# A change to a kernel

A Trainium2 kernel in Tile. Each change is traced through the code before it is run; then its result is given, and at the end why.

## The reference

~~~python
import numpy as np
import jax
import jax.numpy as jnp
def _softmax(x, axis=-1):
    return jax.nn.softmax(x, axis=axis)
def _gelu(x):
    return jax.nn.gelu(x, approximate=True)
def _silu(x):
    return jax.nn.silu(x)
def _sigmoid(x):
    return jax.nn.sigmoid(x)
def _layernorm(x, axis=-1, eps=1e-05):
    m = jnp.mean(x, axis=axis, keepdims=True)
    v = jnp.var(x, axis=axis, keepdims=True)
    return (x - m) / jnp.sqrt(v + eps)
def _scatter_add(tgt, idx, src, axis=0):
    return tgt.at[idx].add(src)
def _segment_sum(src, seg, n):
    return jax.ops.segment_sum(src, seg, n)
kernel_name = 'mk_prb_d1_jaxref_r4_9d34b8'
def setup_inputs(seed: int=0):
    np.random.seed(seed)
    _w = jnp.asarray
    def _L0_attn_setup():
        import jax, jax.numpy as jnp
        import numpy as np
        B, L, C, H, W = (4, 1024, 256, 16, 128)
        D = C // H
        STRIDE = W // 2
        def _local_attention(x, w_qkv, b_qkv, w_out, b_out):
            b, l, c = x.shape
            pad = -l % W
            x = jnp.pad(x, ((0, 0), (0, pad), (0, 0)))
            lp = l + pad
            qkv = (x @ w_qkv + b_qkv).reshape(b, lp, 3, H, D).transpose(2, 0, 3, 1, 4)
            q, k, v = (qkv[0], qkv[1], qkv[2])
            nw = (lp - W) // STRIDE + 1
            idx = jnp.arange(nw)[:, None] * STRIDE + jnp.arange(W)[None, :]
            qw = q[:, :, idx, :]
            kw = k[:, :, idx, :]
            vw = v[:, :, idx, :]
            scores = jnp.einsum('bhnqd,bhnkd->bhnqk', qw, kw) / jnp.sqrt(jnp.float32(D))
            probs = jax.nn.softmax(scores, axis=-1)
            ow = jnp.einsum('bhnqk,bhnkd->bhnqd', probs, vw)
            o = ow.transpose(0, 2, 3, 1, 4).reshape(b, nw * W, c)
            o = o @ w_out + b_out
            return o[:, :l, :]
        key = jax.random.key(seed)
        k0, k1, k2 = jax.random.split(key, 3)
        s = 0.02
        return {'x': jax.random.normal(k0, (B, L, C), jnp.float32), 'w_qkv': jax.random.normal(k1, (C, 3 * C), jnp.float32) * s, 'b_qkv': jnp.zeros((3 * C,), jnp.float32), 'w_out': jax.random.normal(k2, (C, C), jnp.float32) * s, 'b_out': jnp.zeros((C,), jnp.float32)}
    _L0_attn_in = _L0_attn_setup()
    def _L0_ffn_setup():
        import jax, jax.numpy as jnp
        import numpy as np
        TOP_K = 2
        key = jax.random.key(seed)
        k1, k2, k3, k4 = jax.random.split(key, 4)
        B, T, D, H, E = (2, 512, 256, 512, 8)
        x = jax.random.normal(k1, (B, T, D), dtype=jnp.float32)
        w12 = jax.random.normal(k2, (E, 2 * H, D), dtype=jnp.float32) * D ** (-0.5)
        w3 = jax.random.normal(k3, (E, D, H), dtype=jnp.float32) * H ** (-0.5)
        gate_w = jax.random.normal(k4, (E, D), dtype=jnp.float32) * D ** (-0.5)
        return {'x': x, 'w12': w12, 'w3': w3, 'gate_w': gate_w}
    _L0_ffn_in = _L0_ffn_setup()
    _d = {'L0_attn_x': _L0_attn_in['x'], 'L0_attn_w_qkv': _L0_attn_in['w_qkv'], 'L0_attn_b_qkv': _L0_attn_in['b_qkv'], 'L0_attn_w_out': _L0_attn_in['w_out'], 'L0_attn_b_out': _L0_attn_in['b_out'], 'L0_ffn_w12': _L0_ffn_in['w12'], 'L0_ffn_w3': _L0_ffn_in['w3'], 'L0_ffn_gate_w': _L0_ffn_in['gate_w']}
    _x0 = _d['L0_attn_x']
    _d['L0_attn_x'] = jax.random.normal(jax.random.fold_in(jax.random.key(seed), 1), (8, 512, 256), dtype=_x0.dtype)
    del _x0
    return _d
def reference(L0_attn_x, L0_attn_w_qkv, L0_attn_b_qkv, L0_attn_w_out, L0_attn_b_out, L0_ffn_w12, L0_ffn_w3, L0_ffn_gate_w):
    def _L0_attn_ref(x, w_qkv, b_qkv, w_out, b_out):
        import jax, jax.numpy as jnp
        import numpy as np
        B, L, C, H, W = (4, 1024, 256, 16, 128)
        D = C // H
        STRIDE = W // 2
        def _local_attention(x, w_qkv, b_qkv, w_out, b_out):
            b, l, c = x.shape
            pad = -l % W
            x = jnp.pad(x, ((0, 0), (0, pad), (0, 0)))
            lp = l + pad
            qkv = (x @ w_qkv + b_qkv).reshape(b, lp, 3, H, D).transpose(2, 0, 3, 1, 4)
            q, k, v = (qkv[0], qkv[1], qkv[2])
            nw = (lp - W) // STRIDE + 1
            idx = jnp.arange(nw)[:, None] * STRIDE + jnp.arange(W)[None, :]
            qw = q[:, :, idx, :]
            kw = k[:, :, idx, :]
            vw = v[:, :, idx, :]
            scores = jnp.einsum('bhnqd,bhnkd->bhnqk', qw, kw) / jnp.sqrt(jnp.float32(D))
            probs = jax.nn.softmax(scores, axis=-1)
            ow = jnp.einsum('bhnqk,bhnkd->bhnqd', probs, vw)
            o = ow.transpose(0, 2, 3, 1, 4).reshape(b, nw * W, c)
            o = o @ w_out + b_out
            return o[:, :l, :]
        return _local_attention(x, w_qkv, b_qkv, w_out, b_out)
    def _L0_ffn_ref(x, w12, w3, gate_w):
        import jax, jax.numpy as jnp
        import numpy as np
        TOP_K = 2
        E = gate_w.shape[0]
        H = w3.shape[-1]
        scores = jnp.einsum('btd,ed->bte', x, gate_w)
        topk_scores, topk_idx = jax.lax.top_k(scores, TOP_K)
        topk_probs = jax.nn.softmax(topk_scores, axis=-1)
        total_probs = jnp.sum(jax.nn.one_hot(topk_idx, E, dtype=topk_probs.dtype) * topk_probs[..., None], axis=-2)
        h12 = jnp.einsum('btd,ehd->bteh', x, w12)
        h1, h2 = (h12[..., :H], h12[..., H:])
        hidden = jax.nn.silu(h1) * h2
        expert_out = jnp.einsum('bteh,edh->bted', hidden, w3)
        y = jnp.sum(total_probs[..., None] * expert_out, axis=-2)
        return y
    x = L0_attn_x
    xn = _layernorm(x, axis=-1)
    x = x + _L0_attn_ref(xn, L0_attn_w_qkv, L0_attn_b_qkv, L0_attn_w_out, L0_attn_b_out) + _L0_ffn_ref(xn, L0_ffn_w12, L0_ffn_w3, L0_ffn_gate_w)
    return x
_drawn_inputs = setup_inputs
def setup_inputs(seed=0):
    import zlib
    import numpy as np
    out = dict(_drawn_inputs(seed))
    spreads = {'L0_attn_b_qkv': (0.0, 0.285), 'L0_attn_b_out': (0.0, 0.1)}
    factors = {'L0_attn_w_qkv': 7.014}
    for name, (base, spread) in spreads.items():
        noise = np.random.default_rng([zlib.crc32(name.encode()), seed]).standard_normal(out[name].shape)
        drawn = base * np.exp(spread * noise) if base else spread * noise
        out[name] = jnp.asarray(drawn.astype(out[name].dtype))
    for name, factor in factors.items():
        out[name] = (out[name] * factor).astype(out[name].dtype)
    return out
~~~

## The kernel

This version passes the check below. Parts that the changes do not touch are left out, as marked.

~~~python
from contextlib import ExitStack
import concourse.bass as bass
import concourse.tile as tile
from concourse import mybir
from concourse.masks import make_identity
from concourse._compat import with_exitstack
F32 = mybir.dt.float32
I32 = mybir.dt.int32
AF = mybir.ActivationFunctionType
ALU = mybir.AluOpType
AX = mybir.AxisListType
PSUM = bass.MemoryType.PSUM
DRAM = bass.MemoryType.DRAM
PE = mybir.EngineType.PE
SP = mybir.EngineType.SP
P = 128
B, L, C = 8, 512, 256
HEADS, D = 16, 16
W, STRIDE = 128, 64
NWIN = L // W
LQ = (NWIN - 1) * STRIDE + W
E, FF = 8, 512
KC = C // P
FC = FF // P
NT = L // P
HP = 32
NJ = P // HP
NG = HEADS // NJ
ND = NG // 2
VW = 18
NPAIR = HEADS // 2
VBUFS = 2
EPS = 1e-5
MASKED = -1e38
TT = B * NT
SLOTS = 2 * TT + E - 1
W3AT = KC * 2 * FF
EW = W3AT + FC * C
ROW = C + 4
GROUPS = ((0, 2), (2, 5), (5, 8))
TG = 3 * NT
SCAN = 8
REGION = B * L + P
SPARE = E * REGION
BEYOND = 1e6
FIRST, SECOND = (-(-(2 * b * L - E * (P - 1)) // P) for _, b in GROUPS[:2])
EARLY = 8
TILE_US = 5.5
REST = 1
@with_exitstack
def tile_attn_moe_block(
    ctx: ExitStack,
    tc: tile.TileContext,
    x: bass.AP,
# ... lines 55 to 64 left out
):
    nc = tc.nc
    const = ctx.enter_context(tc.tile_pool(name="const", bufs=1))
    res = ctx.enter_context(tc.tile_pool(name="res", bufs=1))
    small = ctx.enter_context(tc.tile_pool(name="small", bufs=2))
    k5 = ctx.enter_context(tc.tile_pool(name="k5", bufs=4))
    we = ctx.enter_context(tc.tile_pool(name="we", bufs=3))
    k2 = ctx.enter_context(tc.tile_pool(name="k2", bufs=12))
    k1 = ctx.enter_context(tc.tile_pool(name="k1", bufs=12))
    ps_s = ctx.enter_context(tc.tile_pool(name="ps_s", bufs=4, space=PSUM))
    ps_h = ctx.enter_context(tc.tile_pool(name="ps_h", bufs=2, space=PSUM))
    ps_m = ctx.enter_context(tc.tile_pool(name="ps_m", bufs=1, space=PSUM))
    ps_t = ctx.enter_context(tc.tile_pool(name="ps_t", bufs=1, space=PSUM))
    dram = ctx.enter_context(tc.tile_pool(name="dram", bufs=1, space=DRAM))
    xg = dram.tile([SPARE + P, ROW], F32, name="xg")
    sums = out.rearrange("b l c -> (b l) c")
    row_all = res.tile([P, TT, ROW], F32, name="row_all")
    xnT = [res.tile([P, KC, L], F32, tag=f"xnT{b}", name=f"xnT{b}") for b in range(B)]
    def load(b, t0, t1):
        nc.sync.dma_start(
            out=row_all[:, b * NT + t0 : b * NT + t1, :C],
            in_=x[b, t0 * P : t1 * P].rearrange("(t p) c -> p t c", p=P),
        )
    for b in range(2):
        for t in range(0, NT, 2):
            load(b, t, t + 2)
    wqk_in = we.tile([P, EW], F32, tag="we", name="wqk_in")[:, : KC * 2 * NG * P]
# ... lines 92 to 95 left out
    for b in range(2, B):
        load(b, 0, NT)
    wv_in = k5.tile([P, KC, HEADS, VW], F32, tag="k5", name="wv_in")
    nc.sync.dma_start(
# ... lines 100 to 102 left out
    eps = const.tile([P, 1], F32, name="eps")
    nc.gpsimd.memset(eps, EPS)
    gw = const.tile([P, KC, P], F32, name="gw")
# ... lines 106 to 109 left out
    bqk = const.tile([P, 2 * NG], F32, name="bqk")
    nc.scalar.dma_start(out=bqk, in_=b_qk)
    bv_in = k5.tile([P, HEADS * VW], F32, tag="k5", name="bv_in")
    nc.sync.dma_start(out=bv_in, in_=b_v.partition_broadcast(P))
    wo = const.tile([P, KC, C], F32, name="wo")
# ... lines 115 to 119 left out
    bo = const.tile([P, C], F32, name="bo")
    nc.sync.dma_start(out=bo, in_=b_out.partition_broadcast(P))
    added = [
        nc.sync.dma_start(
            out=sums.rearrange("(p r) c -> p (r c)", p=P),
# ... lines 125 to 127 left out
    ident = const.tile([P, P], F32, name="ident")
# ... lines 129 to 135 left out
    order = const.tile([P, E], F32, name="order")
    for e in range(E):
        nc.gpsimd.memset(order[:, e : e + 1], float(e - E))
    region = const.tile([P, E], F32, name="region")
    for e in range(E):
        nc.gpsimd.memset(region[:, e : e + 1], float(e * REGION))
    afteri = const.tile([P, E], I32, name="afteri")
    nc.gpsimd.iota(afteri, pattern=[[REGION, E]], base=0, channel_multiplier=1)
    after = const.tile([P, E], F32, name="after")
    nc.gpsimd.tensor_copy(after, afteri)
    ones = const.tile([P, P], F32, name="ones")
    nc.gpsimd.memset(ones, 1.0)
    earlier = const.tile([P, P], F32, name="earlier")
# ... lines 149 to 157 left out
    none = const.tile([P, E, ROW], F32, name="none")
    nc.vector.memset(none, 0.0)
    nc.gpsimd.iota(
        none[:, 0, C : C + 1].bitcast(I32), pattern=[[0, 1]], base=0, channel_multiplier=1
    )
    nc.scalar.dma_start(out=xg[SPARE:], in_=none[:, 0, :])
    pairi = const.tile([P, 2], I32, name="pairi")
    nc.gpsimd.iota(pairi, pattern=[[P, 2]], base=0, channel_multiplier=1)
    pair = const.tile([P, 2], F32, name="pair")
    nc.gpsimd.tensor_copy(pair, pairi)
    placei = k2.tile([P, P], I32, tag="k2", name="placei")
    nc.gpsimd.iota(placei, pattern=[[1, P]], base=1, channel_multiplier=0)
    places = const.tile([P, P], F32, name="places")
    nc.gpsimd.tensor_copy(places, placei)
    counti = const.tile([P, SLOTS], I32, name="counti")
    nc.gpsimd.iota(counti, pattern=[[1, SLOTS]], base=0, channel_multiplier=0)
    count = const.tile([P, SLOTS], F32, name="count")
    nc.gpsimd.tensor_copy(count, counti)
    scan = []
    for i in range(2):
        t = const.tile([P, SCAN + 1 + TG, E], F32, tag=f"scan{i}", name=f"scan{i}")
        nc.gpsimd.memset(t[:, : SCAN + 1, :], 0.0)
        scan.append(t)
    tiles = []
    shift = const.tile([P, E], F32, name="shift")
    nc.gpsimd.memset(shift, BEYOND)
    for i in range(2):
        t = const.tile([P, E + E], F32, tag=f"tiles{i}", name=f"tiles{i}")
        nc.gpsimd.memset(t[:, :E], 0.0)
        tiles.append(t)
    mpads = []
    for i in range(2):
        mpad = const.tile([P, NG, P], F32, tag=f"mpad{i}", name=f"mpad{i}")
        nc.gpsimd.memset(mpad, 0.0)
        mpads.append(mpad)
    vs = []
    for i in range(VBUFS):
        v = const.tile([P, NPAIR, 2 * HP], F32, tag=f"v{i}", name=f"v{i}")
        nc.gpsimd.memset(v, 0.0)
        vs.append(v)
    half = const.tile([P, 2 * HP], F32, name="half")
    nc.gpsimd.memset(half, 0.0)
    nc.gpsimd.memset(half[:, :D], 1.0)
    nc.gpsimd.memset(half[:, HP + D :], 1.0)
    wqk = const.tile([P, KC, 2, ND, P], F32, name="wqk")
# ... lines 203 to 210 left out
    own = const.tile([P, 2], F32, name="own")
    halves = ident.rearrange("p (j s r) -> p j s r", j=NJ, s=2)
    swap = k2.tile([P, NJ, 2, D], F32, tag="k2", name="swap")
# ... lines 214 to 216 left out
    own_q = const.tile([P, 2], F32, name="own_q")
    nc.vector.tensor_scalar(own_q, own, D**-0.5, None, ALU.mult)
    bqk_s = const.tile([P, 2 * NG], F32, name="bqk_s")
    swapped = ps_m.tile([P, 512], F32, tag="m", name="swapped")
    nc.tensor.matmul(
        swapped[:, : 2 * NG],
        swap.rearrange("p j s r -> p (j s r)"),
# ... lines 224 to 228 left out
    bq = const.tile([P, 2, NG], F32, name="bq")
    for i, b_ in enumerate((bqk, bqk_s)):
        nc.vector.tensor_scalar(bq[:, i, :], b_[:, :NG], D**-0.5, None, ALU.mult)
    wv = const.tile([P, KC, HEADS, D], F32, name="wv")
    nc.gpsimd.tensor_copy(wv, wv_in[:, :, :, :D])
    bv = small.tile([P, KC, NG, 2 * D], F32, tag="bv", name="bv", bufs=1)
# ... lines 235 to 239 left out
    sides = ps_t.tile([P, 2, C], F32, tag="t", name="sides")
    def pass_bias():
        pb = ps_h.tile([P, 512], F32, tag="h", name="pb")
        for k in range(KC):
            nc.tensor.transpose(
                pb[:, k * P : (k + 1) * P], bv[:, k].rearrange("p c d -> p (c d)"), ident
            )
        bvs = small.tile([P, KC * P], F32, tag="bvs", name="bvs", bufs=1)
        nc.scalar.copy(bvs, pb[:, : KC * P])
        pb = ps_h.tile([P, 512], F32, tag="h", name="pb")
        for k in range(KC):
            nc.tensor.matmul(
                pb[:, :C],
                bvs[:, k * P : (k + 1) * P],
                wo[:, k, :],
                start=(k == 0),
                stop=(k == KC - 1),
            )
        nc.vector.tensor_tensor(bo, pb[:, :C], bo, ALU.add)
    norms = []
    def measure(b, behind=None):
        xn = row_all[:, b * NT : (b + 1) * NT, :C]
        mv = small.tile([P, NT, 2], F32, tag="mv", name="mv")
        for t in range(NT):
            st = small.tile([P, 6], F32, tag="st", name="st")
            stats = nc.vector.bn_stats(st, xn[:, t, :])
            if behind is not None:
                in_order(stats, behind)
            nc.vector.bn_aggr(mv[:, t, :], st)
        rstd = const.tile([P, NT], F32, tag=f"rstd{b}", name=f"rstd{b}")
        nc.scalar.activation(rstd, mv[:, :, 1], AF.Sqrt, bias=eps)
        nc.vector.reciprocal(rstd, rstd)
        off = const.tile([P, NT], F32, tag=f"off{b}", name=f"off{b}")
        nc.vector.scalar_tensor_tensor(
            off, mv[:, :, 0], -1.0, rstd, ALU.mult, ALU.mult
        )
        norms.append((rstd, off))
    def turn_tokens(b):
        xn = row_all[:, b * NT : (b + 1) * NT, :C]
        rstd, off = norms[b]
        for t in range(NT):
            if t % 2:
                nc.scalar.activation(
                    xn[:, t, :],
                    xn[:, t, :],
                    AF.Identity,
                    bias=off[:, t : t + 1],
                    scale=rstd[:, t : t + 1],
                )
            else:
                nc.vector.tensor_scalar(
                    xn[:, t, :],
                    xn[:, t, :],
                    rstd[:, t : t + 1],
                    off[:, t : t + 1],
                    ALU.mult,
                    ALU.add,
                )
        for k in range(KC):
            pt = ps_s.tile([P, L], F32, tag="s", name="pt")
            for t in range(NT):
                nc.tensor.transpose(
                    pt[:, t * P : (t + 1) * P], xn[:, t, k * P : (k + 1) * P], ident
                )
            if k % 2:
                nc.vector.tensor_copy(xnT[b][:, k, :], pt)
            else:
                nc.scalar.copy(xnT[b][:, k, :], pt)
    def gate(b):
        scores = ps_s.tile([P, NT, P], F32, tag="s", name="scores")
        for t in range(NT):
            for k in range(KC):
                nc.tensor.matmul(
                    scores[:, t, :],
                    xnT[b][:, k, t * P : (t + 1) * P],
                    gw[:, k, :],
                    start=(k == 0),
                    stop=(k == KC - 1),
                )
        return scores[:, :, :E]
    def desk(t, name):
        return small.tile([P, TG + 1, E], F32, tag=name, name=name)[:, :t, :]
    def row(t, name, dtype=F32):
        return small.tile([P, TG], dtype, tag=name, name=name)[:, :t]
    def over_e(t):
        return t.unsqueeze(2).to_broadcast([P, t.shape[-1], E])
    def part(n, name):
        return (
            const.tile([P, n], I32, name=f"expert_{name}"),
            const.tile([P, n], I32, name=f"begin_{name}"),
            const.tile([P, n], F32, name=f"less_{name}"),
        )
    ends = (FIRST, SECOND, SLOTS)
    parts = [
        part(n - m, f"part{j}") for j, (m, n) in enumerate(zip((0,) + ends[:-1], ends))
    ]
    def group_of(i):
        return sum(i >= end for end in ends[:-1])
    def entry(i):
        j = group_of(i)
        return parts[j], i - (0, FIRST, SECOND)[j]
    def choose(group, scores):
        t0, t = group[0] * NT, (group[1] - group[0]) * NT
        order_b = order.unsqueeze(1).to_broadcast([P, t, E])
        s, hit, one1, rest, one2, both = (
            desk(t, n) for n in ("s", "hit", "one1", "rest", "one2", "both")
        )
        m1, m2, first = row(t, "m1"), row(t, "m2"), row(t, "first")
        rows = row_all[:, t0 : t0 + t, :]
        def first_best(sc, m, one, first):
            nc.vector.tensor_tensor(hit, sc, over_e(m), ALU.is_ge)
            nc.vector.tensor_tensor(hit, hit, order_b, ALU.mult)
            nc.vector.tensor_reduce(first, hit, AX.X, ALU.min)
            nc.vector.tensor_tensor(one, order_b, over_e(first), ALU.is_equal)
        for i, part in enumerate(scores):
            nc.vector.tensor_copy(s[:, i * NT : (i + 1) * NT, :], part)
        nc.vector.tensor_reduce(m1, s, AX.X, ALU.max)
        first_best(s, m1, one1, rows[:, :, C + 1])
        nc.vector.scalar_tensor_tensor(rest, one1, MASKED, s, ALU.mult, ALU.add)
        nc.vector.tensor_reduce(m2, rest, AX.X, ALU.max)
        nc.vector.tensor_tensor(m1, m1, m2, ALU.subtract)
        nc.scalar.activation(rows[:, :, C + 2], m1, AF.Tanh, scale=0.5)
        nc.vector.tensor_scalar(
            rows[:, :, C + 3], rows[:, :, C + 2], -0.5, 0.5, ALU.mult, ALU.add
        )
        first_best(rest, m2, one2, first)
        nc.vector.tensor_tensor(both, one1, one2, ALU.add)
        nc.vector.tensor_copy(scan[0][:, SCAN + 1 : SCAN + 1 + t, :], both)
        step, a = 1, 0
        while step <= t:
            nc.vector.tensor_tensor(
                scan[1 - a][:, SCAN : SCAN + 1 + t, :],
                scan[a][:, SCAN : SCAN + 1 + t, :],
                scan[a][:, SCAN - step : SCAN + 1 + t - step, :],
                ALU.add,
            )
            step, a = 2 * step, 1 - a
        before = desk(t + 1, "before")
        nc.vector.tensor_copy(before, scan[a][:, SCAN : SCAN + 1 + t, :])
        ranked = nc.vector.tensor_copy(scan[0][:, SCAN, :], before[:, t, :])
        return ranked, t0, t, one1, one2, both, before
    idle = const.tile([P, 2, E], F32, name="idle")
    def note_idle(both, rank):
        others = small.tile([P, 2, E], F32, tag="others", name="others", bufs=1)
        nc.vector.tensor_scalar(others, both[:, :2, :], -1.0, 1.0, ALU.mult, ALU.add)
        nc.vector.scalar_tensor_tensor(
            idle,
            rank[:, : 2 * E].rearrange("p (t e) -> p t e", e=E),
            -1.0,
            pair.unsqueeze(2).to_broadcast([P, 2, E]),
            ALU.mult,
            ALU.add,
        )
        nc.vector.scalar_tensor_tensor(idle, idle, 1.0, others, ALU.add, ALU.mult)
    def idle_tokens(total):
        inverse = small.tile([P, E], F32, tag="inverse", name="inverse", bufs=1)
        for e0 in range(0, E, NG):
            token = bank("token").rearrange("p (e q) -> p e q", q=P)
            for e in range(e0, e0 + NG):
                if e % 2 == 0:
                    at = k2.tile([P, 2, 2, P], F32, tag="k2", name="at")
# ... lines 401 to 409 left out
                for t in range(2):
                    nc.tensor.matmul(
                        token[:, e - e0, :],
                        at[:, e % 2, t, :],
# ... lines 414 to 418 left out
        some, few = (
            small.tile([P, E], F32, tag=n, name=n, bufs=1) for n in ("some", "few")
        )
        nc.vector.tensor_scalar(some, inverse, pair[:, :1], None, ALU.subtract)
        nc.vector.tensor_scalar(few, total, float(P), None, ALU.is_lt)
        nc.vector.tensor_tensor(some, some, few, ALU.mult)
        nc.vector.tensor_scalar(
            none[:, :, C].bitcast(I32), some, pair[:, :1], None, ALU.add
        )
    def place(t0, t, one1, one2, both, before):
        pr = bank("rank")[:, : t * E]
        nc.tensor.matmul(
            pr,
            ones,
            before[:, :t, :].rearrange("p t e -> p (t e)"),
            start=True,
            stop=False,
        )
        nc.tensor.matmul(
            pr, earlier, both.rearrange("p t e -> p (t e)"), start=False, stop=True
        )
        slot = desk(t, "slot")
        nc.vector.tensor_tensor(
            slot,
            pr.rearrange("p (t e) -> p t e", e=E),
            region.unsqueeze(1).to_broadcast([P, t, E]),
            ALU.add,
        )
        found = []
        for i, one in enumerate((one1, one2)):
            at, ix = row(t, "at"), row(t, f"ix{i}", I32)
            nc.vector.tensor_tensor(one, one, slot, ALU.mult)
            nc.vector.tensor_reduce(at, one, AX.X, ALU.add)
            nc.vector.tensor_copy(ix, at)
            found.append(ix)
        if t0 == 0:
            note_idle(both, pr)
        return t0, t, found
    def running(held):
        nc.vector.tensor_copy(tiles[0][:, E:], held)
        step, i = 1, 0
        while step < E:
            nc.vector.tensor_tensor(
                tiles[1 - i][:, E:],
                tiles[i][:, E:],
                tiles[i][:, E - step : 2 * E - step],
                ALU.add,
            )
            step, i = 2 * step, 1 - i
        return tiles[i][:, E:]
    def table(n, part, held, taken):
        expert, begin, less = part
        nc.vector.tensor_scalar(
            shift[:, : E - 1], held[:, : E - 1], float(-P), float(REGION), ALU.mult, ALU.add
        )
        if taken is not None:
            skip = small.tile([P, E], F32, tag="skip", name="skip", bufs=1)
# ... lines 476 to 485 left out
            )
        upto = running(held)
        past = small.tile([P, SLOTS, E], F32, tag="past", name="past", bufs=1)[:, :n, :]
        nc.vector.tensor_tensor(
# ... lines 490 to 495 left out
        nc.vector.tensor_copy(expert, less)
        nc.vector.tensor_scalar(less, less, float(-E), None, ALU.add)
        nc.vector.tensor_tensor(
            past, past, shift.unsqueeze(1).to_broadcast([P, n, E]), ALU.mult
        )
        to = small.tile([P, SLOTS], F32, tag="to", name="to", bufs=1)[:, :n]
        nc.vector.tensor_reduce(to, past, AX.X, ALU.add)
        nc.vector.scalar_tensor_tensor(to, count[:, :n], float(P), to, ALU.mult, ALU.add)
        if taken is not None:
            begun = small.tile([P, 1], F32, tag="begun", name="begun", bufs=1)
            nc.vector.tensor_scalar(begun, taken[:, :1], float(P), None, ALU.mult)
            nc.vector.tensor_scalar(to, to, begun, None, ALU.add)
        nc.vector.tensor_scalar(begin, to, float(SPARE), None, ALU.min)
    used = const.tile([P, 1 + E], F32, name="used")
    nc.gpsimd.memset(used, 0.0)
    wholes = [const.tile([P, E], F32, tag=f"whole{j}", name=f"whole{j}") for j in range(2)]
    def totals(before, t):
        total = bank("total")[:, :E]
        nc.tensor.matmul(total, ones, before[:, t, :], start=True, stop=True)
        return total
    def fill(total, most, off):
        full = small.tile([P, E, TT], F32, tag="full", name="full", bufs=1)[:, :, :most]
        rows = small.tile([P, E], F32, tag="rows", name="rows", bufs=1)
        nc.vector.tensor_scalar(rows, total, off, None, ALU.add)
        nc.vector.scalar_tensor_tensor(
            full,
# ... lines 522 to 527 left out
        held = small.tile([P, E], F32, tag="held", name="held", bufs=1)
        nc.vector.tensor_reduce(held, full, AX.X, ALU.add)
        return held
    def full_tiles(j, before, t):
        taken = wholes[j - 1] if j else None
        held = fill(totals(before, t), GROUPS[j][1] * NT, float(1 - P))
        if j:
            nc.vector.tensor_tensor(held, held, taken, ALU.subtract)
        n = ends[j] - (ends[j - 1] if j else 0)
        table(n, parts[j], held, taken)
        nc.vector.tensor_scalar(used[:, 1:], running(held), float(n), None, ALU.min)
        nc.vector.tensor_tensor(wholes[j], used[:, 1:], used[:, :E], ALU.subtract)
        if j:
            nc.vector.tensor_tensor(wholes[j], wholes[j], taken, ALU.add)
    def other_tiles(before, t):
        total = totals(before, t)
        beyond = small.tile([P, E], F32, tag="beyond", name="beyond", bufs=1)
        beyond_i = small.tile([P, E], I32, tag="beyond_i", name="beyond_i", bufs=1)
        nc.vector.tensor_tensor(beyond, total, after, ALU.add)
        nc.vector.tensor_copy(beyond_i, beyond)
        rows = small.tile([P, E], F32, tag="all_rows", name="all_rows", bufs=1)
        nc.vector.tensor_copy(rows, total)
        idle_tokens(rows)
        total = rows
        held = fill(total, TT, 0.0)
        nc.vector.tensor_tensor(held, held, wholes[1], ALU.subtract)
        table(SLOTS - SECOND, parts[2], held, wholes[1])
        return beyond_i
    def in_order(ins, other):
        tc.add_manual_dep(
            ins.ins,
            other.ins.name,
            mybir.DependencyInfo(
                mybir.DependencyClass.NoSync, mybir.DependencyReason.SCHED_ONLY
            ),
            reason="order of issue",
        )
    def add(dma):
        tc.add_manual_dep(
            dma.ins,
            added[-1].ins.name,
            mybir.DependencyInfo(
                mybir.DependencyClass.Sync, mybir.DependencyReason.DATA
            ),
            reason="sums in the same rows",
        )
        if last is not None and sent:
            in_order(dma, sent[-1])
        added.append(dma)
    sent, counts, last = [], [], None
    def send(rows, ix):
        i = nc.gpsimd.indirect_dma_start(
            out=xg,
            out_offset=bass.IndirectOffsetOnAxis(ap=ix, axis=0),
            in_=rows,
            in_offset=None,
        )
        if sent:
            tc.declare_no_dep(i.ins, group="sent", reason="no two rows go to one place")
        tc.add_to_no_dep_group("sent", i.ins)
        for j in range(len(counts)):
            tc.declare_no_dep(i.ins, group=f"full{j}", reason="no row of these tiles")
            tc.add_to_no_dep_group(f"full{j}", i.ins)
        if last is not None:
            in_order(i, added[-1])
            tc.add_manual_dep(
                i.ins,
                last.ins.name,
                mybir.DependencyInfo(
                    mybir.DependencyClass.Sync, mybir.DependencyReason.DATA
                ),
                reason="few at a time",
            )
        sent.append(i)
    def rows_of(t0, t, found):
        return [
            (row_all[:, t0 + i, :], ix[:, i : i + 1]) for i in range(t) for ix in found
        ]
    banks = [(ps_m, "m"), (ps_h, "h"), (ps_h, "h")]
    def bank(name):
        banks.append(banks.pop(0))
        pool, tag = banks[-1]
        return pool.tile([P, 512], F32, tag=tag, name=name)
    def attention(b):
        qT = k5.tile([P, NG, LQ], F32, tag="k5", name=f"qT{b}")
        kT = k5.tile([P, NG, LQ], F32, tag="k5", name=f"kT{b}")
        for d in range(ND):
            for side, dst in ((0, qT), (1, kT)):
                pq = bank("pq")
                for k in range(KC):
                    nc.tensor.matmul(
                        pq[:, :LQ],
                        wqk[:, k, side, d, :],
                        xnT[b][:, k, :LQ],
                        start=(k == 0),
                        stop=(k == KC - 1),
                    )
                for i, b_ in enumerate((bqk, bqk_s)):
                    g = 2 * d + i
                    bias = b_[:, side * NG + g : side * NG + g + 1]
                    if side == 0 and len(banks) > 1:
                        nc.scalar.activation(
                            dst[:, g, :],
                            pq[:, :LQ],
                            AF.Identity,
                            bias=bq[:, i, g : g + 1],
                            scale=own_q[:, i : i + 1],
                        )
                    elif side == 0:
                        nc.vector.tensor_scalar(
                            dst[:, g, :],
                            pq[:, :LQ],
                            bias,
                            own_q[:, i : i + 1],
                            ALU.add,
                            ALU.mult,
                        )
                    else:
                        nc.scalar.activation(
                            dst[:, g, :],
                            pq[:, :LQ],
                            AF.Identity,
                            bias=bias,
                            scale=own[:, i : i + 1],
                        )
                yield
        for n in range(NWIN):
            yield from window(b, n, qT, kT)
        add(
            nc.gpsimd.dma_start(
                out=out[b].rearrange("(t p) c -> p t c", p=P),
                in_=row_all[:, b * NT : (b + 1) * NT, :C],
                accum_op=ALU.add,
            )
        )
    def window(b, n, qT, kT):
        w0 = n * STRIDE
        pv = bank("pval")
        for k in range(KC):
            nc.tensor.matmul(
                pv[:, :C],
                xnT[b][:, k, w0 : w0 + W],
                wv[:, k].rearrange("p h d -> p (h d)"),
                start=(k == 0),
                stop=(k == KC - 1),
            )
# ... lines 674 to 677 left out
        )
        mpad = mpads[b % 2]
        scs = [ps_s.tile([P, NG, W], F32, tag="s", name=f"sc{j}") for j in range(NJ)]
        for g in range(NG):
            for j in range(NJ):
                rows = slice(j * HP, (j + 1) * HP)
                nc.tensor.matmul(
                    scs[j][:, g, :],
                    qT[rows, g, w0 : w0 + W],
                    kT[rows, g, w0 : w0 + W],
                    start=True,
                    stop=True,
                )
        for j in range(NJ):
# ... lines 692 to 698 left out
            )
        yield
        pm = bank("pm")
        for g in range(NG):
            nc.tensor.transpose(pm[:, g * P : (g + 1) * P], mpad[:, g, :], ident)
        qa = k2.tile([P, NG, W], F32, tag="k2", name="qa")
        nc.vector.tensor_tensor(
            qa, pm.rearrange("p (g q) -> p g q", g=NG), qT[:, :, w0 : w0 + W], ALU.add
        )
        yield
        sts = [ps_s.tile([P, NG, W], F32, tag="s", name=f"scT{j}") for j in range(NJ)]
        for g in range(NG):
            for j in range(NJ):
                rows = slice(j * HP, (j + 1) * HP)
                nc.tensor.matmul(
                    sts[j][:, g, :],
                    kT[rows, g, w0 : w0 + W],
                    qa[rows, g, :],
                    start=True,
                    stop=True,
                )
        prs = []
        for j in range(NJ):
            pr = k2.tile([P, NG, W], F32, tag="k2", name="pr")
            nc.scalar.activation(pr, sts[j], AF.Exp)
            prs.append(pr)
        yield
        po = ps_s.tile([P, 2, KC, W], F32, tag="s", name="po")
        for j in range(NJ):
            k, side = divmod(j, 2)
            half_ = slice(side * HP, (side + 1) * HP)
            for i, of in enumerate((lambda g: v[:, g * KC + k, half_], lambda g: half[:, half_])):
                for g in range(NG):
                    nc.tensor.matmul(
                        po[g * HP : (g + 1) * HP, i, k, :],
                        of(g),
                        prs[j][:, g, :],
                        start=(j == 0 and i == 0),
                        stop=(j == NJ - 1 and i == 1),
                        skip_group_check=True,
                    )
        oT = k1.tile([P, KC, W], F32, tag="k1", name="oT")
        nc.vector.reciprocal(oT, po[:, 1])
        nc.vector.tensor_tensor(oT, po[:, 0], oT, ALU.mult)
        yield
        pp = bank("pp")
        for k in range(KC):
            nc.tensor.matmul(
                pp[:, :C], oT[:, k, :], wo[:, k, :], start=(k == 0), stop=(k == KC - 1)
            )
        nc.vector.tensor_tensor(row_all[:, b * NT + n, :C], pp[:, :C], bo, ALU.add)
        yield
    def in_turn(gens):
        live, gens = [], list(gens)
        while gens or live:
            while gens and len(live) < 2:
                live.append(gens.pop(0))
            for g in list(live):
                if next(g, live) is live:
                    live.remove(g)
                else:
                    yield
    def fetch(i):
        g = k1.tile([P, ROW], F32, tag="k1", name="xgt")
        (_, begin, _), k = entry(i)
        at = nc.values_load(
            begin[0:1, k : k + 1],
            engines=(SP,),
            min_val=0,
            max_val=SPARE,
            skip_runtime_bounds_check_because="SPARE at most",
        )
        dma = nc.sync.dma_start(out=g, in_=xg[bass.ds(at, P), :])
        j = group_of(i)
        if j < len(ends) - 1:
            tc.declare_no_dep(
                dma.ins, group=f"full{j}", reason="no row of these tiles is among those sent later"
            )
            tc.add_to_no_dep_group(f"full{j}", dma.ins)
        assert len(counts) > j
        for s in sent[: counts[j]]:
            tc.add_manual_dep(
# ... lines 781 to 788 left out
    def turn(g):
        for k in range(KC):
            nc.tensor.transpose(
                sides[:, 0, k * P : (k + 1) * P], g[:, k * P : (k + 1) * P], ident
            )
        gT = k1.tile([P, KC, P], F32, tag="k1", name="xgT")
        nc.scalar.copy(gT.rearrange("p k t -> p (k t)"), sides[:, 0])
        return gT
    def weights(i):
        (expert, _, _), k = entry(i)
# ... lines 799 to 805 left out
        w = we.tile([P, EW], F32, tag="we", name="we")
# ... lines 807 to 810 left out
        nc.sync.dma_start(
            out=w[:, W3AT:].rearrange("p (k c) -> p k c", k=FC),
            in_=w3t[bass.ds(e, 1)].rearrange("o (k p) c -> p (o k) c", p=P),
        )
        return w
    def hidden(gT, w, half):
        nonlocal last
        p = ps_h.tile([P, FC, P], F32, tag="h", name=f"h{half + 1}")
        for f in range(FC):
            for k in range(KC):
                at = k * 2 * FF + half * FF + f * P
                product = nc.tensor.matmul(
                    p[:, f, :],
                    w[:, at : at + P],
                    gT[:, k, :],
                    start=(k == 0),
                    stop=(k == KC - 1),
                )
        last = product
        return p.rearrange("p f t -> p (f t)")
    def gated(ph):
        s = k2.tile([P, FF], F32, tag="k2", name="tanh")
        nc.scalar.activation(s, ph[0], AF.Tanh, scale=0.5)
        nc.vector.scalar_tensor_tensor(s, s, 1.0, ph[0], ALU.add, ALU.mult)
        hid = k2.tile([P, FF], F32, tag="k2", name="hid")
        nc.vector.tensor_tensor(hid, ph[1], s, ALU.mult)
        return hid
    def project(i, g, hid, w):
        py = sides[:, 1]
        for f in range(FC):
            nc.tensor.matmul(
                py,
                hid[:, f * P : (f + 1) * P],
# ... lines 844 to 847 left out
        (_, _, less), k = entry(i)
        wt = small.tile([P, 2], F32, tag="wt", name="wt")
# ... lines 850 to 860 left out
        y = k1.tile([P, C], F32, tag="k1", name="y")
        nc.vector.tensor_scalar(y, py, wt[:, 1:2], None, ALU.mult)
        add(
            nc.gpsimd.indirect_dma_start(
# ... lines 865 to 868 left out
                in_=y,
                in_offset=None,
                compute_op=ALU.add,
            )
        )
    def experts():
        ws = [weights(0), weights(1)]
        got = [fetch(0), fetch(1)]
        turned = turn(got[0])
        before = None
        for i in range(SLOTS):
            if i + 2 in ends[:-1]:
                send_all(1 + ends.index(i + 2))
            if i + 2 < SLOTS:
                got.append(fetch(i + 2))
            ph = [hidden(turned, ws[i], 0)]
            yield 1.8
            if i + 1 < SLOTS:
                following = turn(got[i + 1])
            if i + 1 == SLOTS:
                project(*before)
            ph.append(hidden(turned, ws[i], 1))
            hid = gated(ph)
            yield 2.0
            if before is not None and i + 1 < SLOTS:
                project(*before)
            if i + 2 < SLOTS:
                ws.append(weights(i + 2))
            yield 1.7
            before = (i, got[i], hid, ws[i])
            turned = following
        project(*before)
    with tc.manual_schedule(engines={PE}):
        stages = in_turn(attention(b) for b in range(B))
        n_stages = B * (2 * ND + 5 * NWIN)
        done = 0
        def stage(n):
            nonlocal done
            for _ in range(n):
                next(stages)
                done += 1
        (b0, b1), (b2, b3), (b4, b5) = GROUPS
        for b in range(b1):
            measure(b)
        for b in range(b1):
            turn_tokens(b)
        ranked, *chosen = choose(GROUPS[0], [gate(b) for b in range(b1)])
        stage(EARLY)
        for r in rows_of(*place(*chosen)):
            send(*r)
        counts.append(len(sent))
        for b in range(b2, b3):
            measure(b, ranked if b > b2 else None)
            if b == b2:
                full_tiles(0, chosen[-1], chosen[1])
        scores = []
        for b in range(b2, b3):
            turn_tokens(b)
            scores.append(gate(b))
        pass_bias()
        _, *chosen = choose(GROUPS[1], scores)
        waiting = rows_of(*place(*chosen))
        del banks[1:]
        def others():
            nonlocal chosen
            measure(b4)
            yield
            full_tiles(1, chosen[-1], chosen[1])
            yield
            scores = []
            for b in range(b4, b5):
                turn_tokens(b)
                if b + 1 < b5:
                    measure(b + 1)
                yield
                scores.append(gate(b))
                yield
            _, *chosen = choose(GROUPS[2], scores)
            for _ in range(5):
                yield
            later = rows_of(*place(*chosen))
            yield
            yield
            beyond = other_tiles(chosen[-1], chosen[1])
            later.extend((none[:, e, :], beyond[:, e : e + 1]) for e in range(E))
            send_all(1)
            waiting.extend(later)
            yield
        steps = others()
        def send_all(j):
            if j == 2:
                for _ in steps:
                    pass
            while waiting and len(counts) <= j:
                send(*waiting.pop(0))
            if len(counts) <= j:
                counts.append(len(sent))
        due, at, sends = 0.0, 0.0, 0.0
        for us in experts():
            at += us
            due += us * (n_stages - EARLY) / ((SLOTS - REST) * TILE_US)
            while due >= 1.0 and done < n_stages:
                stage(1)
                due -= 1.0
            next(steps, None)
            if len(counts) == 1:
                sends += us * (counts[0] * 3 / 2) / ((FIRST - 2) * TILE_US)
            else:
                sends += us * (counts[0] * 2) / ((SECOND - FIRST - 2) * TILE_US)
            while sends >= 1.0 and waiting:
                send(*waiting.pop(0))
                sends -= 1.0
            sends = min(sends, 1.0)
            if done == n_stages:
                next(stages, None)
def kernel(
    L0_attn_x,
# ... lines 986 to 992 left out
):
# ... lines 994 to 1021 left out
    nc = bacc.Bacc("TRN2", target_bir_lowering=False, num_devices=1)
    arrays, args = {}, []
    for name, a in ins.items():
        a = np.ascontiguousarray(a)
        arrays[f"in_{name}"] = a
        args.append(
            nc.dram_tensor(
# ... lines 1029 to 1031 left out
    args.append(nc.dram_tensor("out_0", (B, L, C), F32, kind="ExternalOutput").ap())
    with tile.TileContext(nc) as tc:
        tile_attn_moe_block(tc, *args)
    r = run_bass_kernel_spmd(nc, [arrays], core_ids=[0])
    return r.results[0]["out_0"]
~~~

## The check

Each version is built for the chip and then run in the instruction-level simulator with its race detector on. The run must end, and the outputs must be finite and agree with the reference within bounds. A version can fail by a data race, a semaphore race, a deadlock, NaN or inf, wrong values, a read of memory that it has not written, or a refusal by the build. The simulator fills memory that was never written with NaN and refuses most reads of bytes that still belong to an earlier tile. Tile gives a tile its slot at its first write; tiles of one tag take their slots in the order in which the code first writes them, while other ready work may be reordered; a deadlock over slots is found when the kernel is built. The race detector takes semaphore waits and drains, with what follows from them, as order. Queue order serves between TensorE's matmuls and transposes, except in the row-tile case below; on another engine it does not order a compute instruction's write after an earlier compute instruction's read, whatever the distance. It also counts as data races, when nothing orders them, two engines on one PSUM bank and 32-partition quadrant, reads included; two matmuls from different row tiles of one tiling mode into one bank and quadrant; and two Pool instructions in which different Q7 cores both read or both write the same 16 partitions, the cores being counted from each operand's start partition. A wait on an engine's compute instruction covers its earlier compute instructions. Most reads of SBUF or PSUM bytes last written under another tensor's name are refused, padding included.

## Change 1, to the kernel above

~~~diff
--- before.py
+++ after.py
@@ -45,6 +45,7 @@
 BEYOND = 1e6
 FIRST, SECOND = (-(-(2 * b * L - E * (P - 1)) // P) for _, b in GROUPS[:2])
 EARLY = 8
+WITH_ROW = 1.6
 TILE_US = 5.5
 REST = 1
 @with_exitstack
@@ -589,7 +590,8 @@
             tc.declare_no_dep(i.ins, group=f"full{j}", reason="no row of these tiles")
             tc.add_to_no_dep_group(f"full{j}", i.ins)
         if last is not None:
-            in_order(i, added[-1])
+            if len(added) > 1:
+                in_order(i, added[-1])
             tc.add_manual_dep(
                 i.ins,
                 last.ins.name,
@@ -608,6 +610,9 @@
         banks.append(banks.pop(0))
         pool, tag = banks[-1]
         return pool.tile([P, 512], F32, tag=tag, name=name)
+    def product(*args, **kwargs):
+        nonlocal last
+        last = nc.tensor.matmul(*args, **kwargs)
     def attention(b):
         qT = k5.tile([P, NG, LQ], F32, tag="k5", name=f"qT{b}")
         kT = k5.tile([P, NG, LQ], F32, tag="k5", name=f"kT{b}")
@@ -615,7 +620,7 @@
             for side, dst in ((0, qT), (1, kT)):
                 pq = bank("pq")
                 for k in range(KC):
-                    nc.tensor.matmul(
+                    product(
                         pq[:, :LQ],
                         wqk[:, k, side, d, :],
                         xnT[b][:, k, :LQ],
@@ -664,7 +669,7 @@
         w0 = n * STRIDE
         pv = bank("pval")
         for k in range(KC):
-            nc.tensor.matmul(
+            product(
                 pv[:, :C],
                 xnT[b][:, k, w0 : w0 + W],
                 wv[:, k].rearrange("p h d -> p (h d)"),
@@ -681,7 +686,7 @@
         for g in range(NG):
             for j in range(NJ):
                 rows = slice(j * HP, (j + 1) * HP)
-                nc.tensor.matmul(
+                product(
                     scs[j][:, g, :],
                     qT[rows, g, w0 : w0 + W],
                     kT[rows, g, w0 : w0 + W],
@@ -710,7 +715,7 @@
         for g in range(NG):
             for j in range(NJ):
                 rows = slice(j * HP, (j + 1) * HP)
-                nc.tensor.matmul(
+                product(
                     sts[j][:, g, :],
                     kT[rows, g, w0 : w0 + W],
                     qa[rows, g, :],
@@ -729,7 +734,7 @@
             half_ = slice(side * HP, (side + 1) * HP)
             for i, of in enumerate((lambda g: v[:, g * KC + k, half_], lambda g: half[:, half_])):
                 for g in range(NG):
-                    nc.tensor.matmul(
+                    product(
                         po[g * HP : (g + 1) * HP, i, k, :],
                         of(g),
                         prs[j][:, g, :],
@@ -743,7 +748,7 @@
         yield
         pp = bank("pp")
         for k in range(KC):
-            nc.tensor.matmul(
+            product(
                 pp[:, :C], oT[:, k, :], wo[:, k, :], start=(k == 0), stop=(k == KC - 1)
             )
         nc.vector.tensor_tensor(row_all[:, b * NT + n, :C], pp[:, :C], bo, ALU.add)
@@ -814,19 +819,17 @@
         )
         return w
     def hidden(gT, w, half):
-        nonlocal last
         p = ps_h.tile([P, FC, P], F32, tag="h", name=f"h{half + 1}")
         for f in range(FC):
             for k in range(KC):
                 at = k * 2 * FF + half * FF + f * P
-                product = nc.tensor.matmul(
+                product(
                     p[:, f, :],
                     w[:, at : at + P],
                     gT[:, k, :],
                     start=(k == 0),
                     stop=(k == KC - 1),
                 )
-        last = product
         return p.rearrange("p f t -> p (f t)")
     def gated(ph):
         s = k2.tile([P, FF], F32, tag="k2", name="tanh")
@@ -912,51 +915,51 @@
             measure(b)
         for b in range(b1):
             turn_tokens(b)
-        ranked, *chosen = choose(GROUPS[0], [gate(b) for b in range(b1)])
+        _, *chosen = choose(GROUPS[0], [gate(b) for b in range(b1)])
         stage(EARLY)
-        for r in rows_of(*place(*chosen)):
-            send(*r)
+        pass_bias()
+        waiting = rows_of(*place(*chosen))
+        full_tiles(0, chosen[-1], chosen[1])
+        due = 0.0
+        while waiting:
+            due += WITH_ROW
+            send(*waiting.pop(0))
+            stage(int(due))
+            due -= int(due)
         counts.append(len(sent))
-        for b in range(b2, b3):
-            measure(b, ranked if b > b2 else None)
-            if b == b2:
-                full_tiles(0, chosen[-1], chosen[1])
-        scores = []
-        for b in range(b2, b3):
-            turn_tokens(b)
-            scores.append(gate(b))
-        pass_bias()
-        _, *chosen = choose(GROUPS[1], scores)
-        waiting = rows_of(*place(*chosen))
+        early = done
         del banks[1:]
         def others():
-            nonlocal chosen
-            measure(b4)
-            yield
-            full_tiles(1, chosen[-1], chosen[1])
-            yield
-            scores = []
-            for b in range(b4, b5):
-                turn_tokens(b)
-                if b + 1 < b5:
-                    measure(b + 1)
+            for j, (b0, b1) in enumerate(GROUPS[1:], 1):
+                measure(b0)
                 yield
-                scores.append(gate(b))
+                scores, held = [], None
+                for b in range(b0, b1):
+                    turn_tokens(b)
+                    if b + 1 < b1:
+                        measure(b + 1)
+                    yield
+                    scores.append(gate(b))
+                    if j > 1:
+                        yield
+                _, *chosen = choose(GROUPS[j], scores)
+                for _ in range(4):
+                    yield
+                if j > 1:
+                    send_all(j - 1)
+                waiting.extend(rows_of(*place(*chosen)))
                 yield
-            _, *chosen = choose(GROUPS[2], scores)
-            for _ in range(5):
-                yield
-            later = rows_of(*place(*chosen))
-            yield
-            yield
-            beyond = other_tiles(chosen[-1], chosen[1])
-            later.extend((none[:, e, :], beyond[:, e : e + 1]) for e in range(E))
-            send_all(1)
-            waiting.extend(later)
-            yield
+                if j + 1 < len(GROUPS):
+                    full_tiles(j, chosen[-1], chosen[1])
+                    yield
+                else:
+                    yield
+                    beyond = other_tiles(chosen[-1], chosen[1])
+                    waiting.extend((none[:, e, :], beyond[:, e : e + 1]) for e in range(E))
+                    yield
         steps = others()
         def send_all(j):
-            if j == 2:
+            if j == len(GROUPS) - 1:
                 for _ in steps:
                     pass
             while waiting and len(counts) <= j:
@@ -966,15 +969,15 @@
         due, at, sends = 0.0, 0.0, 0.0
         for us in experts():
             at += us
-            due += us * (n_stages - EARLY) / ((SLOTS - REST) * TILE_US)
+            due += us * (n_stages - early) / ((SLOTS - REST) * TILE_US)
             while due >= 1.0 and done < n_stages:
                 stage(1)
                 due -= 1.0
             next(steps, None)
             if len(counts) == 1:
-                sends += us * (counts[0] * 3 / 2) / ((FIRST - 2) * TILE_US)
+                sends += us * (counts[0] * 3 / 2) / ((FIRST - 5.5) * TILE_US)
             else:
-                sends += us * (counts[0] * 2) / ((SECOND - FIRST - 2) * TILE_US)
+                sends += us * (counts[0] * 2) / ((SECOND - FIRST - 6) * TILE_US)
             while sends >= 1.0 and waiting:
                 send(*waiting.pop(0))
                 sends -= 1.0
~~~

### Trace

1. Hunks, in order.
 - `WITH_ROW = 1.6` is added.
 - `send` issues `in_order(i, added[-1])` only if `len(added) > 1`.
 - A helper `product` runs a matmul and sets `last`.
 - The matmuls of `attention`, `window` and `hidden` go through `product`. They touch the same PSUM tiles (tags m, h, s) with the same flags.
 - Group 0's sends leave the tight loop and are mixed with `stage(int(due))`. `pass_bias` and `full_tiles(0, ...)` move ahead of them.
 - The work for group 1 (batches 2 to 4) moves into `others()`, which now loops over both later groups.
 - `send_all` compares with `len(GROUPS) - 1`, which is 2. The pacing uses `early = done`, `FIRST - 5.5` and `SECOND - FIRST - 6`.

2. `product` and `last`. `sent, counts, last = [], [], None` stands in the enclosing function before any call, so `nonlocal last` binds. `hidden` no longer assigns `product` or `last`, so the name there is the helper. Operands and start/stop flags are passed through unchanged. This closes.

3. `send` and `add`. aside, the first send follows `stage(EARLY)`, whose matmuls now go through `product`, so `last` is a q/k matmul of attention and the send gets a Sync edge to it. That matmul is traced earlier, so the edge points backwards in program order. `added` then holds only the entry made at setup, and `len(added) > 1` is false, so no order edge to that DMA is drawn. Once an `add` has run, `added[-1]` is an accumulate traced before the send. `add` ties itself to `sent[-1]`, also traced earlier. All these edges point backwards, so they form no cycle. This closes.

4. Stage numbering. ND = 2, so `attention` yields 2*2 = 4 times in its q/k part, since the `yield` sits inside the `side` loop. `window` yields 5 times: after the first scores, after `qa`, after `prs`, after `oT`, and after `nc.vector.tensor_tensor(row_all[:, b * NT + n, :C], pp[:, :C], bo, ALU.add)`. One batch takes 4 + 5*4 = 24 stages, which agrees with `n_stages` = 192. `in_turn` keeps two generators live and yields after each `next`, so batch 0 has the odd global stages and batch 1 the even ones, up to 48.
 The write of window n comes in the batch's own stage 4 + 5(n+1), that is 9, 14, 19 and 24. For batch 0 these are global stages 17, 27, 37 and 47. For batch 1 they are 18, 28, 38 and 48.

5. What group 0's sends read. `rows_of` gives `(row_all[:, t0 + i, :], ix[:, i : i + 1])` for i in 0..7, two entries per i. Sends 0 and 1 read tile 0, sends 6 and 7 read tile 3, and sends 8 and 9 read tile 4, which is batch 1's first tile (NT = 4). The bytes needed are the normalised tokens that `turn_tokens` left in `[:C]`, plus the routing columns C to C+3. The window write of step 4 replaces `[:C]` of that same tile with the attention output. Is each send traced before that write?

6. The new loop by hand, with done = 8 at entry.
 - Send 0: due 1.6, one stage, done 9, due 0.6.
 - Send 1: due 2.2, two stages, done 11.
 - Send 2: due 1.8, one stage, done 12.
 - Send 3: due 2.4, two stages, done 14.
 - Send 4: due about 2.0, two stages, done 16. If rounding leaves it just below 2, one stage, done 15.
 - Send 5: done 17 either way.
 - Send 6: due 2.2, two stages, done 19. Global stage 18 has now run.
 - Send 7: due 1.8, one stage, done 20.
 - Send 8 reads tile 4 at done 20. Send 9 reads it at done 22.
 Batch 1's window 0 wrote tile 4 in stage 18, so both sends are traced after that write.

7. Could the tracing order be harmless? The sends and the write name the same tile `row_all` and the same range. Tile follows read-after-write in traced order, so sends 8 and 9 wait for the write and then read it. No declaration exempts that pair: `declare_no_dep` in `send` names the groups "sent" and "full{j}", which hold xg DMAs, while the write is a Vector instruction outside them. The 128 tokens of batch 1, tile 4, therefore go to both of their experts as attention output plus `bo` in place of the normalised x. Their tanh weights and order column are intact, since columns C onward are not written by the window. The results are finite but belong to another input.

8. The other tiles of group 0. Tile 0: sends 0 and 1 at done 8 and 9, write at 17. Tile 1: sends 2 and 3 at 11 and 12, write at 27. Tiles 2 and 3 are sent by done 19, writes at 37 and 47. Tile 5: sends 10 and 11 at done 24 and 25, write at 28. Tile 6: sends 12 and 13 at 27 and 28, write at 38. Tile 7 is sent by done 32, write at 48. Only tile 4 is late.

9. Later groups. The loop ends at done 8 + 25 = 33. FIRST = ceil(1032/128) = 9, SECOND = ceil(4104/128) = 33, and SLOTS = 71. The stage rate is 159/385, about 0.41 per microsecond and 2.3 per slot. `turn_tokens(2)` comes in the second step of `others`, well ahead of stage 49, where attention(2) first reads `xnT[2]`. Group 1's rows are queued around the tenth step, and by `send_all(1)` at i = 7, near stage 50, all of them are sent. Batch 2's first write is at 65, so that closes. `send_all(2)` at i = 31 falls near stage 103. Batch 5's first write is at 96 + 18 = 114, so that closes too.

10. `pass_bias` now runs after stage 8. The first reader of `bo`, the `pp` evacuation, is at stage 17, so the order holds. `full_tiles(0, ...)` uses group 0's `before` ahead of group 1's `choose`. The `ix` tiles come from `small` with two buffers, and the third pair is written after `send_all(1)`, so every send that frees the first pair has been traced. `fetch` and `table` are partly left out; their printed parts are not altered.

11. Size of the error. The affected tokens are 128 of 4096. Their expert term comes from an unrelated vector, so the error there is as large as the expert term itself. Nothing later restores it: the accumulate adds `y` to `out`, and the attention row is added separately.

12. Weighing. The late sends 8 and 9 are certain on every schedule, because the traced order fixes them and the synchronisation enforces it. No cycle or unordered access was found elsewhere. The forecast is finite, wrong values in batch 1's first 128 tokens.

Verdict before the run: it gives wrong values (chance of passing: 4 in 100).

### Result

The version gave wrong values.

~~~text
output 0 (8, 512, 256): relative error 6.698e-02 (under 2e-2 is asked for); farthest at (1, 60, 7): -0.05983348935842514 for -2.2503771781921387
~~~

## Trying a fix

Steps 6 and 7 found this fault: the element (1, 60, 7) lies in batch 1's first 128 tokens, tile 4, and 6.698e-02 is the error from that one tile. A repair can trace sends 8 and 9 before stage 18; reordering the rows keeps `WITH_ROW`.

~~~diff
--- before.py
+++ after.py
@@ -919,5 +919,11 @@
         stage(EARLY)
         pass_bias()
-        waiting = rows_of(*place(*chosen))
+        rows = rows_of(*place(*chosen))
+        waiting = [
+            r
+            for t in range(NT)
+            for k in range(t, len(rows) // 2, NT)
+            for r in rows[2 * k : 2 * k + 2]
+        ]
         full_tiles(0, chosen[-1], chosen[1])
         due = 0.0
~~~

Tiles go out as 0, 4, 1, 5, 2, 6, 3, 7. Their second sends come at done 9, 12, 16, 19, 22, 25, 28 and 32, ahead of the writes in stages 17, 18, 27, 28, 37, 38, 47 and 48. Sixteen sends and 33 stages remain, and every edge still points backwards. Later groups are sent by stages near 50 and 104, before 65 and 114. A fault hidden in left-out lines is the remaining risk. Chance of passing: 90 in 100.

The patched version passed the check.

The check's pass confirms that reordering group 0's rows was enough; the patched version was not run on a chip. The patch cures the fault: each send of a row is now traced before the window that is written over it. The rows of sends 8 and 9 now go out as sends 2 and 3. It gives up only the tile order of group 0's sends, and keeps `WITH_ROW`, the mixing with stages and 33 stages at the loop's end. The change's other hunks were never run alone.

## Why change 1 failed

The rule comes from the code: the sends of a row must be traced before the window write that reuses its tile in `row_all`, because Tile orders the two accesses as they are traced and a late send reads the newer data. In the earlier passing kernel all sixteen sends of group 0 followed `stage(EARLY)`, at done = 8, before the first write in stage 17.

By the code a chip would compute the same wrong rows, since the bad order is the program's own; not run there.

The trace in hindsight. Steps 4 to 7 decided it, and the recount agrees with them and with step 9: 25 stages in the loop, done 33 at its end. Step 8's "Only tile 4 is late" holds for all eight tiles. The result was finite and wrong, as forecast, and the farthest element lay in the tokens that step 12 named. Step 9 on later groups agrees with the recount and with the patched version, which keeps their pacing and passed. `fetch` and `table`, partly left out, were set aside rather than guessed at.

To carry over. When sends of rows are interleaved with stages that overwrite those rows in place, compare for each tile the stage count at its last send with the stage of its overwrite, counting how alternating generators number the stages.
